# A change to a kernel

A Trainium2 kernel in Tile for eight cores. Each change is traced through the code before it is run; then its result is given, and at the end why.

## The inputs

From the reference program:

~~~python
kernel_name = 'mk_adaln_d1_jaxref_r4_48d38d'
~~~

The reference program's inputs, by name, type and shape, before any split over the cores:

~~~text
L0_attn_x: bfloat16 [4, 1024, 256]
L0_attn_w_qkv: bfloat16 [768, 256]
L0_attn_b_qkv: bfloat16 [768]
L0_attn_w_o: bfloat16 [256, 256]
L0_attn_b_o: bfloat16 [256]
L0_ffn_gate_weight: bfloat16 [32, 256]
L0_ffn_e_score_correction_bias: bfloat16 [32]
L0_ffn_experts_gate_up: bfloat16 [32, 256, 256]
L0_ffn_experts_down: bfloat16 [32, 256, 128]
L0_ffn_shared_gate_w: bfloat16 [256, 256]
L0_ffn_shared_up_w: bfloat16 [256, 256]
L0_ffn_shared_down_w: bfloat16 [256, 256]
L0_c: bfloat16 [4, 256]
L0_wmod: bfloat16 [256, 1536]
~~~

## The kernel

This version passes the check below.

~~~python
import concourse.tile as tile
from concourse import mybir, bass
AF = mybir.ActivationFunctionType
ALU = mybir.AluOpType
AX = mybir.AxisListType
BF = mybir.dt.bfloat16
F16 = mybir.dt.float16
F32 = mybir.dt.float32
F32R = mybir.dt.float32r
B8 = ("core_a", "core_b", "hbm")
def input_shard_spec():
    return {
        "L0_attn_x": (("core_a", "core_b"), None, None),
        "L0_attn_w_qkv": ("hbm", None),
        "L0_attn_b_qkv": ("hbm",),
        "L0_c": (("core_a", "core_b"), None),
    }
def kernel(tc, ins, outs):
    nc = tc.nc
    x_d = ins["L0_attn_x"]
    with (
        tc.sbuf_pool(name="cst", bufs=1) as cst,
        tc.sbuf_pool(name="wrk", bufs=2) as wrk,
        tc.psum_pool(name="psS", bufs=2) as psS,
        tc.psum_pool(name="psG", bufs=3) as psG,
        tc.psum_pool(name="psO", bufs=1) as psO,
        tc.tile_pool(name="drm", bufs=2, space=bass.MemoryType.DRAM) as drm,
    ):
        x_sb = wrk.tile([128, 8, 256], BF, name="x_sb", tag="xs", bufs=1)
        xv = x_d[0].rearrange("(t p) d -> p t d", p=128)
        nc.scalar.dma_start(out=x_sb[:, 0:4, :], in_=xv[:, 0:4, :])
        nc.sync.dma_start(out=x_sb[:, 4:8, :], in_=xv[:, 4:8, :])
        c_col = cst.tile([128, 2], BF, name="c_col")
        nc.scalar.dma_start(out=c_col[:], in_=ins["L0_c"][0].rearrange("(k p) -> p k", p=128))
        wmod = cst.tile([128, 2, 1536], BF, name="wmod")
        wmv = ins["L0_wmod"][:].rearrange("(k p) n -> p k n", p=128)
        nc.sync.dma_start(out=wmod[:, :, 0:512], in_=wmv[:, :, 0:512])
        wqT = cst.tile([128, 2, 384], BF, name="wqT")
        nc.sync.dma_start_transpose(wqT[:], ins["L0_attn_w_qkv"][:])
        b_all = cst.tile([128, 384], BF, name="b_all")
        nc.gpsimd.dma_start(out=b_all[:], in_=ins["L0_attn_b_qkv"][:].rearrange("(o n) -> o n", o=1).broadcast_to([128, 384]))
        nc.sync.dma_start(out=wmod[:, :, 512:1536], in_=wmv[:, :, 512:1536])
        bo_b = cst.tile([128, 256], BF, name="bo_b")
        nc.gpsimd.dma_start(out=bo_b[:], in_=ins["L0_attn_b_o"][:].rearrange("(o n) -> o n", o=1).broadcast_to([128, 256]))
        eb_b = cst.tile([128, 32], BF, name="eb_b")
        nc.gpsimd.dma_start(out=eb_b[:], in_=ins["L0_ffn_e_score_correction_bias"][:].rearrange("(o n) -> o n", o=1).broadcast_to([128, 32]))
        xo = cst.tile([128, 4, 256], BF, name="xo")
        pid = nc.gpsimd.partition_id()
        nc.gpsimd.dma_start(out=xo[:], in_=x_d[0, bass.ds((pid % 2) * 512, 512), :].rearrange("(k p) d -> p k d", p=128))
        woT = cst.tile([128, 2, 256], BF, name="woT")
        nc.sync.dma_start_transpose(woT[:], ins["L0_attn_w_o"][:])
        gtT = cst.tile([128, 2, 32], BF, name="gtT")
        nc.sync.dma_start_transpose(gtT[:], ins["L0_ffn_gate_weight"][:])
        guT = cst.tile([128, 2, 34 * 256], BF, name="guT")
        dnT = cst.tile([128, 34 * 256], BF, name="dnT")
        guf = ins["L0_ffn_experts_gate_up"][:].rearrange("e i h -> (e i) h")
        dnf = ins["L0_ffn_experts_down"][:].rearrange("e o i -> (e o) i")
        for e in range(2):
            nc.sync.dma_start_transpose(guT[:, :, (32 + e) * 256:(32 + e) * 256 + 128], ins["L0_ffn_shared_gate_w"][e * 128:(e + 1) * 128, :])
            nc.sync.dma_start_transpose(guT[:, :, (32 + e) * 256 + 128:(33 + e) * 256], ins["L0_ffn_shared_up_w"][e * 128:(e + 1) * 128, :])
        nc.sync.dma_start_transpose(dnT[:, 32 * 256:34 * 256].rearrange("p (a f) -> p a f", a=2), ins["L0_ffn_shared_down_w"][:])
        for q in range(4):
            nc.sync.dma_start_transpose(guT[:, :, q * 2048:(q + 1) * 2048], guf[q * 2048:(q + 1) * 2048, :])
            nc.sync.dma_start_transpose(dnT[:, q * 2048:(q + 1) * 2048].rearrange("p (a f) -> p a f", a=1), dnf[q * 2048:(q + 1) * 2048, :])
        ones = cst.tile([128, 512], BF, name="ones")
        idf = cst.tile([128, 128], F32, name="idf")
        wq = cst.tile([128, 2, 8, 32], F32R, name="wq")
        wk = cst.tile([128, 2, 8, 32], F32R, name="wk")
        wv = cst.tile([128, 2, 8, 16], BF, name="wv")
        E = cst.tile([128, 128], BF, name="E")
        onesf = cst.tile([128, 1], F32, name="onesf")
        eps = cst.tile([128, 1], F32, name="eps")
        tiny = cst.tile([128, 1], F32, name="tiny")
        mhalf = cst.tile([128, 1], F32, name="mhalf")
        OY = psO.tile([128, 512], F32, name="OY")
        Ov = OY[:, 0:136].rearrange("p (h r d) -> p h r d", h=2, r=4)
        Yv = OY[:, 256:512]
        br2 = cst.tile([1, 2, 8, 32], BF, name="br2")
        V = cst.tile([128, 8, 8, 17], F16, name="V")
        idb = cst.tile([128, 128], BF, name="idb")
        nidx = cst.tile([128, 32], F32, name="nidx")
        ec = cst.tile([128, 2], F32, name="ec")
        sc2 = cst.tile([128, 2, 2], BF, name="sc2")
        mcol = cst.tile([128, 8], F32, name="mcol")
        bcol = cst.tile([128, 5], F32, name="bcol")
        rmask = cst.tile([128, 1], F32, name="rmask")
        st = cst.tile([128, 8, 6], F32, name="st")
        mv = cst.tile([128, 8, 2], F32, name="mv")
        rstd = cst.tile([128, 8], F32, name="rstd")
        nmr = cst.tile([128, 8], F32, name="nmr")
        z = wrk.tile([128, 8, 256], F32, name="z", tag="big")
        E0 = wrk.tile([128, 4096], F32R, name="E0", tag="ev", bufs=1)
        hT = E0[:, 0:2048].rearrange("p (k n) -> p k n", k=2)
        early = [E0[:, 2048 + 512 * i:2560 + 512 * i].bitcast(F32) for i in range(4)]
        KT = cst.tile([128, 2, 1024], F32R, name="KT")
        QT = cst.tile([128, 2, 1024], F32R, name="QT")
        hq = hT.rearrange("p k (s b a) -> p k a b s", b=2, a=8)
        kmh0 = cst.tile([128, 2, 2], F32, name="kmh0")
        kmh1 = cst.tile([128, 2, 2], F32, name="kmh1")
        hT16 = wrk.tile([128, 2, 1024], F16, name="hT16", tag="big")
        def warm(n):
            wm = psG.tile([128, 512], F32, name="wm", tag="gu")
            for _ in range(n):
                nc.tensor.matmul(wm[:], lhsT=ones[:, 0:128], rhs=ones[:], start=True, stop=True)
        def mod_cols(g):
            pm = psG.tile([128, 512], F32, name="pm", tag="gu")
            for n in range(4):
                blk = 6 * g + n
                for k in range(2):
                    nc.tensor.matmul(pm[:, 2 * n:2 * n + 2], lhsT=wmod[:, k, blk * 128:(blk + 1) * 128], rhs=sc2[:, k, :], start=(k == 0), stop=(k == 1))
            yield
            mtmp = wrk.tile([128, 8], F32, name="mtmp")
            nc.vector.tensor_copy(mtmp[:], pm[:, :8])
            mt = mtmp[:].rearrange("p (n t) -> p n t", t=2)
            nc.vector.tensor_tensor(mcol[:, 4 * g:4 * g + 4], mt[:, :, 0], mt[:, :, 1], op=ALU.add)
            nc.vector.tensor_scalar(mcol[:, 4 * g + 2:4 * g + 4], mcol[:, 4 * g + 2:4 * g + 4], 1.0, None, op0=ALU.add)
        def bn(t):
            nc.vector.bn_stats(st[:, t, :], x_sb[:, t, :])
        def aggr(hf):
            for t in range(4 * hf, 4 * hf + 4):
                nc.vector.bn_aggr(mv[:, t, :], st[:, t, :])
            h4 = slice(4 * hf, 4 * hf + 4)
            nc.scalar.activation(rstd[:, h4], mv[:, h4, 1], AF.Ln, bias=eps[:])
            nc.scalar.activation(rstd[:, h4], rstd[:, h4], AF.Exp, scale=-0.5)
        def set_nmr(hf):
            h4 = slice(4 * hf, 4 * hf + 4)
            nc.vector.scalar_tensor_tensor(nmr[:, h4], in0=mv[:, h4, 0], scalar=-1.0, in1=rstd[:, h4], op0=ALU.mult, op1=ALU.mult)
        def set_z(t, eng):
            if eng == "a":
                nc.scalar.activation(z[:, t, :], x_sb[:, t, :], AF.Identity, scale=rstd[:, t:t + 1], bias=nmr[:, t:t + 1])
            else:
                nc.vector.tensor_scalar(z[:, t, :], x_sb[:, t, :], rstd[:, t:t + 1], nmr[:, t:t + 1], op0=ALU.mult, op1=ALU.add)
        def tr_z(hf):
            pz = psS.tile([128, 2, 512], F32, name="pz", tag="S")
            for i in range(4):
                for k in range(2):
                    nc.tensor.transpose(pz[:, k, i * 128:(i + 1) * 128], z[:, 4 * hf + i, k * 128:(k + 1) * 128], idf[:])
            return pz
        def set_hT(hf, pz):
            sl = slice(hf * 512, hf * 512 + 512)
            nc.scalar.activation(hT[:, 0, sl], pz[:, 0, :], AF.Identity, scale=mcol[:, 2:3], bias=mcol[:, 0:1])
            nc.vector.tensor_scalar(hT[:, 1, sl], pz[:, 1, :], mcol[:, 3:4], mcol[:, 1:2], op0=ALU.mult, op1=ALU.add)
            nc.gpsimd.tensor_copy(hT16[:, :, sl], hT[:, :, sl])
        def key_range(kmh):
            km = wrk.tile([128, 2], F32, name="km")
            nc.vector.tensor_tensor(km[:, 0:1], kmh[:, 0, 0:1], kmh[:, 0, 1:2], op=ALU.max)
            nc.vector.tensor_tensor(km[:, 1:2], kmh[:, 1, 0:1], kmh[:, 1, 1:2], op=ALU.min)
            nc.vector.tensor_tensor(km[:], km[:], km[:], op=ALU.mult)
            Ek = wrk.tile([128, 2, 128], BF, name="Ek")
            for i in range(2):
                nc.vector.tensor_scalar(Ek[:, i, :], E[:], km[:, i:i + 1], km[:, i:i + 1], op0=ALU.mult, op1=ALU.mult)
            return Ek
        def mm_k(qd, hf):
            pk = psG.tile([128, 512], F32, name="pk", tag="gu")
            for k in range(2):
                nc.tensor.matmul(pk[:], lhsT=wk[:, k, qd * 4:qd * 4 + 4, :], rhs=hT[:, k, hf * 512:hf * 512 + 512], start=(k == 0), stop=(k == 1))
            return pk
        def mm_q(qd, hf):
            pq = psG.tile([128, 512], F32, name="pq", tag="gu")
            for r2 in range(2):
                o = pq[:].rearrange("p (a b s) -> p a b s", a=4, b=2)[:, :, r2, :]
                for k in range(2):
                    nc.tensor.matmul(o, lhsT=wq[:, k, qd * 4:qd * 4 + 4, :], rhs=hq[:, k, hf * 4:hf * 4 + 4, r2, :], start=(k == 0), stop=(k == 1))
            return pq
        def q_act(hf, pq):
            q_sb, q2 = early[hf], early[2 + hf]
            nc.scalar.activation(q_sb, pq[:], AF.Identity, bias=bcol[:, 0:1])
            nc.scalar.activation(q2, q_sb, AF.Square)
            q4 = wrk.tile([128, 3, 512], BF, name="q4")
            nc.scalar.activation(q4[:, 2, :], q2, AF.Square)
            return q_sb, q4
        def q_split(q_sb, q4):
            nc.vector.scalar_tensor_tensor(q4[:, 0, :], in0=q_sb, scalar=0.0, in1=q4[:, 2, :], op0=ALU.is_gt, op1=ALU.mult)
            nc.gpsimd.tensor_tensor(q4[:, 1, :], q4[:, 2, :], q4[:, 0, :], op=ALU.subtract)
        def calc_c(hf, q4, Ek):
            pc = psG.tile([128, 512], F32, name="pc", tag="gu")
            for i in range(2):
                nc.tensor.matmul(pc[:], lhsT=Ek[:, i, :], rhs=q4[:, i, :], start=(i == 0), stop=(i == 1))
            c1 = early[2 + hf]
            nc.scalar.activation(c1, pc[:], AF.Ln, bias=tiny[:])
            nc.scalar.activation(c1, c1, AF.Exp, scale=0.25)
            return c1
        def set_QT(qd, hf, c1, q_sb):
            nc.vector.scalar_tensor_tensor(QT[:, qd, hf * 512:hf * 512 + 512], in0=c1, scalar=rmask[:], in1=q_sb, op0=ALU.mult, op1=ALU.add)
        def mm_v(g):
            pv = psG.tile([128, 4, 8, 16], F32, name="pv", tag="gu")
            for i in range(4):
                t = 4 * g + i
                for k in range(2):
                    nc.tensor.matmul(pv[:, i], lhsT=hT16[:, k, t * 128:(t + 1) * 128], rhs=wv[:, k, :, :], start=(k == 0), stop=(k == 1))
            return pv
        bva = b_all[:].rearrange("p (h c) -> p h c", c=48)
        bv4 = bva[:, :, 32:48].rearrange("p (o h) c -> p o h c", o=1).broadcast_to([128, 4, 8, 16])
        def set_V(g, pv):
            nc.vector.tensor_tensor(V[:, 4 * g:4 * g + 4, :, 0:16], pv[:], bv4, op=ALU.add)
        wqv = wqT[:].rearrange("p k (h c) -> p k h c", c=48)
        brv = b_all[0:1].rearrange("o (h c) -> o h c", c=48)
        with tc.manual_schedule(engines={mybir.EngineType.PE, mybir.EngineType.Activation, mybir.EngineType.DVE}):
            nc.vector.memset(ones[:], 1.0)
            warm(22)
            nc.vector.memset(idf[:], 0.0)
            nc.gpsimd.affine_select(out=idf[:], in_=idf[:], pattern=[[-1, 128]], compare_op=ALU.not_equal, fill=1.0, base=0, channel_multiplier=1)
            nc.vector.memset(E[:], 0.0)
            nc.gpsimd.memset(wk[:].bitcast(F32), 0.0)
            nc.gpsimd.memset(wq[:].bitcast(F32), 0.0)
            nc.gpsimd.memset(br2[:], 0.0)
            nc.gpsimd.memset(br2[:, 1, :, 16:17], -1.0)
            for t_, v_ in ((onesf, 1.0), (eps, 1e-5), (tiny, 1e-19), (mhalf, -0.5)):
                nc.vector.memset(t_[:], v_)
            for i in range(4):
                nc.vector.memset(E[32 * i:32 * i + 16, 32 * i + 16:32 * i + 17], 1.0)
            nc.vector.memset(OY[:], 0.0)
            nc.scalar.preload_act_table_set("natural_log_exp_and_others")
            for k in range(2):
                nc.gpsimd.tensor_copy(wk[:, k, :, 0:16], wqv[:, k, :, 16:32])
            for k in range(2):
                nc.gpsimd.tensor_scalar(wq[:, k, :, 0:16], wqv[:, k, :, 0:16], 0.25, 0.0, op0=ALU.mult, op1=ALU.add)
            nc.gpsimd.tensor_scalar(br2[:, 0, :, 0:16], brv[:, :, 0:16], 0.25, 0.0, op0=ALU.mult, op1=ALU.add)
            nc.gpsimd.tensor_copy(br2[:, 1, :, 0:16], brv[:, :, 16:32])
            for k in range(2):
                nc.gpsimd.tensor_copy(wv[:, k, :, :], wqv[:, k, :, 32:48])
            nc.scalar.activation(ec[:], c_col[:], AF.Exp, scale=-1.0)
            bn(0)
            bn(1)
            nc.vector.tensor_scalar(ec[:], ec[:], 1.0, None, op0=ALU.add)
            bn(2)
            nc.vector.reciprocal(ec[:], ec[:])
            bn(3)
            aggr(0)
            nc.vector.tensor_tensor(ec[:], ec[:], c_col[:], op=ALU.mult)
            bn(4)
            nc.vector.tensor_copy(sc2[:, :, 0], ec[:])
            set_nmr(0)
            nc.vector.tensor_tensor(sc2[:, :, 1], ec[:], sc2[:, :, 0], op=ALU.subtract)
            mc = mod_cols(0)
            next(mc)
            set_z(0, "a")
            set_z(1, "v")
            bn(5)
            set_z(2, "a")
            set_z(3, "v")
            pz0 = tr_z(0)
            bn(6)
            bn(7)
            aggr(1)
            for _ in mc:
                pass
            set_nmr(1)
            pb = psG.tile([128, 512], F32, name="pb", tag="gu")
            for n in range(4):
                qk, qd = n // 2, n % 2
                nc.tensor.matmul(pb[:, n:n + 1], lhsT=br2[:, qk, qd * 4:qd * 4 + 4, :], rhs=ones[0:1, 0:1], start=True, stop=True)
            nc.tensor.matmul(pb[:, 4:5], lhsT=E[:], rhs=ones[:, 0:1], start=True, stop=True)
            set_z(4, "a")
            set_z(5, "v")
            set_z(6, "a")
            set_z(7, "v")
            set_hT(0, pz0)
            pz1 = tr_z(1)
            nc.vector.tensor_copy(bcol[:], pb[:, :5])
            nc.vector.tensor_scalar(rmask[:], bcol[:, 4:5], 1.0 / 16, None, op0=ALU.mult)
            set_hT(1, pz1)
            pks = [mm_k(0, 0)]
            nc.scalar.activation(KT[:, 0, 0:512], pks[0][:], AF.Identity, bias=bcol[:, 2:3])
            pks.append(mm_k(0, 1))
            nc.scalar.activation(KT[:, 0, 512:1024], pks[1][:], AF.Identity, bias=bcol[:, 2:3])
            pq0 = mm_q(0, 0)
            q0 = q_act(0, pq0)
            for hf in range(2):
                sl = slice(hf * 512, hf * 512 + 512)
                nc.vector.tensor_reduce(kmh0[:, 0, hf:hf + 1], KT[:, 0, sl], axis=AX.X, op=ALU.max)
                nc.vector.tensor_reduce(kmh0[:, 1, hf:hf + 1], KT[:, 0, sl], axis=AX.X, op=ALU.min)
                if hf == 0:
                    pq1 = mm_q(0, 1)
            warm(2)
            q_split(*q0)
            Ek0 = key_range(kmh0)
            c1 = calc_c(0, q0[1], Ek0)
            set_QT(0, 0, c1, q0[0])
            pv0 = mm_v(0)
            q1 = q_act(1, pq1)
            set_V(0, pv0)
            nc.gpsimd.memset(V[:, :, :, 16:17], 1.0)
            pv1 = mm_v(1)
            set_V(1, pv1)
            q_split(*q1)
            c1 = calc_c(1, q1[1], Ek0)
            set_QT(0, 1, c1, q1[0])
        nc.gpsimd.tensor_copy(idb[:], idf[:])
        nc.gpsimd.iota(nidx[:], pattern=[[-1, 32]], base=0, channel_multiplier=0, allow_small_or_imprecise_dtypes=True)
        nc.gpsimd.tensor_scalar(nidx[:], nidx[:], 1e-30, 0.0, op0=ALU.mult, op1=ALU.add)
        KTs = cst.tile([128, 2, 1024], F32R, name="KTs")
        QTs = cst.tile([128, 2, 1024], F32R, name="QTs")
        def prep():
            mc = mod_cols(1)
            next(mc)
            yield
            for _ in mc:
                pass
            gtr = cst.tile([128, 2, 32], F32R, name="gtr")
            nc.gpsimd.tensor_copy(gtr[:], gtT[:])
            scb = wrk.tile([128, 2, 2, 128], BF, name="scb", bufs=1)
            for k in range(2):
                for j in range(2):
                    nc.gpsimd.tensor_scalar(scb[:, k, j, :], ones[:, 0:128], sc2[:, k, j:j + 1], 0.0, op0=ALU.mult, op1=ALU.add)
            yield
            gab = []
            for n, off in ((0, 512), (1, 1280)):
                pg = psG.tile([128, 512], F32, name="pg", tag="gu")
                for k in range(2):
                    for j in range(2):
                        nc.tensor.matmul(pg[:, :256], lhsT=scb[:, k, j, :], rhs=wmod[:, k, off:off + 256], start=(k + j == 0), stop=(k + j == 2))
                yield
                gr = wrk.tile([128, 256], F32, name="gr", bufs=1)
                nc.vector.tensor_copy(gr[:], pg[:, :256])
                sg = wrk.tile([128, 256], F32, name="sg", bufs=1)
                nc.vector.tensor_scalar(sg[:], gr[:], 0.0, 2.0, op0=ALU.is_ge, op1=ALU.mult)
                ab = wrk.tile([128, 256], F32, name="ab", bufs=1)
                nc.vector.tensor_scalar(ab[:], gr[:], -1.0, 0.25, op0=ALU.mult, op1=ALU.max)
                yield
                nc.vector.tensor_tensor(ab[:], ab[:], gr[:], op=ALU.max)
                gt = cst.tile([128, 256], F32, name=f"g{n}")
                nc.vector.scalar_tensor_tensor(gt[:], in0=sg[:], scalar=-1.0, in1=ab[:], op0=ALU.add, op1=ALU.mult)
                gab.append(gt)
                yield
            wo2 = cst.tile([128, 2, 256], F32R, name="wo2")
            for k in range(2):
                nc.gpsimd.tensor_tensor(wo2[:, k, :], woT[:, k, :], gab[0][:], op=ALU.mult)
            gabo = wrk.tile([128, 256], F32, name="gabo", bufs=1)
            nc.gpsimd.tensor_tensor(gabo[:], gab[0][:], bo_b[:], op=ALU.mult)
            for k in range(4):
                nc.gpsimd.tensor_tensor(xb[:, k, :], xo[:, k, :], gabo[:], op=ALU.add)
            sml.update(gtr=gtr, gb=gab[1], wo2=wo2)
        def prep_q1():
            for hf in range(2):
                sl = slice(hf * 512, hf * 512 + 512)
                pk = mm_k(1, hf)
                yield
                nc.vector.tensor_scalar(KT[:, 1, sl], pk[:], bcol[:, 3:4], None, op0=ALU.add)
                yield
                nc.vector.tensor_reduce(kmh1[:, 0, hf:hf + 1], KT[:, 1, sl], axis=AX.X, op=ALU.max)
                yield
                nc.vector.tensor_reduce(kmh1[:, 1, hf:hf + 1], KT[:, 1, sl], axis=AX.X, op=ALU.min)
            qs = []
            for hf in range(2):
                pq = mm_q(1, hf)
                yield
                q_sb, q2 = early[hf], early[2 + hf]
                nc.vector.tensor_scalar(q_sb, pq[:], bcol[:, 1:2], None, op0=ALU.add)
                yield
                nc.gpsimd.tensor_tensor(q2, q_sb, q_sb, op=ALU.mult)
                q4 = wrk.tile([128, 3, 512], BF, name="q4")
                nc.gpsimd.tensor_tensor(q4[:, 2, :], q2, q2, op=ALU.mult)
                qs.append((q_sb, q4))
            yield
            Ek1 = key_range(kmh1)
            yield
            yield
            for q in qs:
                q_split(*q)
                yield
            yield
            for hf, (q_sb, q4) in enumerate(qs):
                c1 = calc_c(hf, q4, Ek1)
                yield
                set_QT(1, hf, c1, q_sb)
            swap(1)
        def swap(qd):
            for T, Ts in ((KT, KTs), (QT, QTs)):
                for g in range(2):
                    nc.sync.dma_start(out=Ts[64 * g:64 * g + 64, qd, :].bitcast(F32), in_=T[64 - 64 * g:128 - 64 * g, qd, :].bitcast(F32))
        sml = {}
        xb = cst.tile([128, 4, 256], F32, name="xb")
        mine = cst.tile([128, 4, 256], BF, name="mine")
        den = cst.tile([128, 4, 2, 8], F32, name="den")
        x1s = cst.tile([128, 4, 256], F32, name="x1s")
        def out_proj(p, a):
            pa = psG.tile([128, 512], F32, name="pa", tag="gu")
            for h in range(2):
                nc.tensor.transpose(pa[:, h * 128:(h + 1) * 128], a[:, h].rearrange("p r d -> p (r d)"), idf[:])
            aT = wrk.tile([128, 2, 2, 64], F32R, name="aT")
            nc.vector.tensor_copy(aT[:].rearrange("p b h s -> p h b s"), pa[:, :256].rearrange("p (h b s) -> p h b s", h=2, b=2))
            po = psG.tile([128, 512], F32, name="po", tag="gu")
            for r2 in range(2):
                nc.tensor.matmul(po[:, :256], lhsT=aT[:, r2].rearrange("p h s -> p (h s)"), rhs=sml["wo2"][:, r2, :], start=(r2 == 0), stop=(r2 == 1))
            nc.vector.tensor_tensor(x1s[:, p, :], po[:, :256], xb[:, p, :], op=ALU.add)
        def S_emit(u):
            p, hf = u // 8, u // 4 % 2
            qd = p // 2
            S = [psS.tile([128, 1024], F32, name="S", tag="S") for _ in range(2)]
            Ps = []
            sl = slice(hf * 512, hf * 512 + 512)
            for g in range(2):
                t = 2 * (u % 4) + g
                for h in range(2):
                    if p == 0 or g == 0:
                        b, K, Q = 64 * (p % 2) + 32 * h, KT, QT
                    else:
                        b, K, Q = 64 * (1 - p % 2) + 32 * h, KTs, QTs
                    nc.tensor.matmul(S[g][:, h * 512:h * 512 + 512], lhsT=K[b:b + 32, qd, t * 128:(t + 1) * 128], rhs=Q[b:b + 32, qd, sl], start=True, stop=True)
            for g in range(2):
                P = wrk.tile([128, 2, 512], BF, name="P", bufs=4)
                nc.scalar.activation(P[:].rearrange("p a b -> p (a b)"), S[g][:], AF.Exp)
                Ps.append(P)
            return Ps
        def AV_emit(u, Ps):
            p = u // 8
            for g in range(2):
                t = 2 * (u % 4) + g
                for h in range(2):
                    for r in range(4):
                        nc.tensor.matmul(Ov[:, h, r, :], lhsT=Ps[g][:, h, r * 128:(r + 1) * 128], rhs=V[:, t, 2 * p + h, :],
                                         start=False, stop=(t == 7), skip_group_check=True)
        avals = {}
        def half_end(p, hf):
            if hf == 0:
                avals[p] = wrk.tile([128, 2, 8, 16], F32, name="a")
            a = avals[p]
            oc = wrk.tile([128, 2, 4, 17], F32, name="oc")
            nc.vector.tensor_copy(oc[:], Ov)
            nc.vector.memset(OY[:, 0:136], 0.0)
            nc.gpsimd.tensor_copy(den[:, p, hf, :].rearrange("p (h r) -> p h r", h=2), oc[:, :, :, 16])
            rec = wrk.tile([128, 2, 4], F32, name="rec")
            nc.vector.reciprocal(rec[:], oc[:, :, :, 16])
            for h in range(2):
                nc.vector.tensor_tensor(a[:, h, 4 * hf:4 * hf + 4, :], oc[:, h, :, 0:16],
                                        rec[:, h].rearrange("p (r o) -> p r o", o=1).broadcast_to([128, 4, 16]), op=ALU.mult)
        chunk = {}
        def chain(p):
            a = avals[p]
            yield "S"
            pa = psG.tile([128, 512], F32, name="pa", tag="gu")
            for h in range(2):
                nc.tensor.transpose(pa[:, h * 128:(h + 1) * 128], a[:, h].rearrange("p r d -> p (r d)"), idf[:])
            yield "W"
            aT = wrk.tile([128, 2, 2, 64], F32R, name="aT")
            nc.vector.tensor_copy(aT[:].rearrange("p b h s -> p h b s"), pa[:, :256].rearrange("p (h b s) -> p h b s", h=2, b=2))
            yield "S"
            x1 = x1s[:, p, :]
            po = psG.tile([128, 512], F32, name="po", tag="gu")
            for r2 in range(2):
                nc.tensor.matmul(po[:, :256], lhsT=aT[:, r2].rearrange("p h s -> p (h s)"), rhs=sml["wo2"][:, r2, :], start=(r2 == 0), stop=(r2 == 1))
            yield "W"
            nc.vector.tensor_tensor(x1, po[:, :256], xb[:, p, :], op=ALU.add)
            yield
            s6 = wrk.tile([128, 6], F32, name="s6")
            nc.vector.bn_stats(s6[:], x1)
            yield
            m2 = wrk.tile([128, 2], F32, name="m2")
            nc.vector.bn_aggr(m2[:], s6[:])
            yield
            ve = wrk.tile([128, 1], F32, name="ve")
            nc.vector.tensor_scalar(ve[:], m2[:, 1:2], 1e-5, None, op0=ALU.add)
            rs = wrk.tile([128, 1], F32, name="rs")
            nc.gpsimd.tensor_tensor(rs[:], ve[:], mhalf[:], op=ALU.pow)
            yield "W"
            z2 = wrk.tile([128, 256], F32, name="z2")
            nc.vector.tensor_scalar(z2[:], x1, m2[:, 0:1], rs[:], op0=ALU.subtract, op1=ALU.mult)
            yield "S"
            pz2 = psG.tile([128, 512], F32, name="pz2", tag="gu")
            h2r = wrk.tile([128, 2, 128], F32R, name="h2r")
            h2 = wrk.tile([128, 2, 128], BF, name="h2")
            for k in range(2):
                nc.tensor.transpose(pz2[:, k * 128:(k + 1) * 128], z2[:, k * 128:(k + 1) * 128], idf[:])
            yield "W"
            for k in range(2):
                nc.vector.tensor_scalar(h2r[:, k, :], pz2[:, k * 128:(k + 1) * 128], mcol[:, 6 + k:7 + k], mcol[:, 4 + k:5 + k], op0=ALU.mult, op1=ALU.add)
            nc.gpsimd.tensor_copy(h2[:], h2r[:])
            chunk[p] = dict(h2=h2)
            yield "S"
            pr = psG.tile([128, 512], F32, name="pr", tag="gu")
            for k in range(2):
                nc.tensor.matmul(pr[:, :32], lhsT=h2r[:, k, :], rhs=sml["gtr"][:, k, :], start=(k == 0), stop=(k == 1))
            sc = wrk.tile([128, 32], F32, name="sc")
            nc.scalar.activation(sc[:], pr[:, :32], AF.Exp, scale=-1.0)
            queue.extend((p, n) for n in range(17))
            yield "S"
            nc.vector.tensor_scalar(sc[:], sc[:], 1.0, None, op0=ALU.add)
            yield
            nc.vector.reciprocal(sc[:], sc[:])
            yield
            sf = wrk.tile([128, 32], F32, name="sf")
            nc.vector.tensor_tensor(sf[:], sc[:], eb_b[:], op=ALU.add)
            yield
            gs = wrk.tile([128, 8], F32, name="gs")
            nc.vector.tensor_reduce(gs[:], sf[:].rearrange("p (g e) -> p g e", e=4), axis=AX.X, op=ALU.max)
            yield
            m8 = wrk.tile([128, 8], F32, name="m8")
            nc.vector.max(m8[:], gs[:])
            yield
            gm = wrk.tile([128, 8], F32, name="gm")
            nc.vector.tensor_scalar(gm[:], gs[:], m8[:, 3:4], None, op0=ALU.is_ge)
            yield
            nc.vector.tensor_tensor(sf[:].rearrange("p (g e) -> p g e", e=4), sf[:].rearrange("p (g e) -> p g e", e=4),
                                    gm[:].rearrange("p (g o) -> p g o", o=1).broadcast_to([128, 8, 4]), op=ALU.mult)
            yield
            nc.vector.tensor_tensor(sf[:], sf[:], nidx[:], op=ALU.add)
            yield
            m8b = wrk.tile([128, 8], F32, name="m8b")
            nc.vector.max(m8b[:], sf[:])
            yield
            wsum = wrk.tile([128, 1], F32, name="wsum")
            w = wrk.tile([128, 32], F32, name="w")
            nc.vector.scalar_tensor_tensor(w[:], in0=sf[:], scalar=m8b[:, 5:6], in1=sc[:], op0=ALU.is_ge, op1=ALU.mult, accum_out=wsum[:])
            yield
            nc.vector.tensor_scalar(wsum[:], wsum[:], 1e-20, None, op0=ALU.add)
            yield
            nc.vector.reciprocal(wsum[:], wsum[:])
            yield
            cmb = wrk.tile([128, 32], BF, name="cmb")
            nc.vector.tensor_scalar(cmb[:], w[:], wsum[:], 1.25, op0=ALU.mult, op1=ALU.mult)
            yield "S"
            pt = psG.tile([128, 1024], BF, name="pt", tag="gu")
            nc.tensor.transpose(pt[:32, :128], cmb[:], idb[:])
            yield "W"
            cT = wrk.tile([32, 128], BF, name="cT")
            nc.vector.tensor_copy(cT[:], pt[:32, :128])
            cb = cbs[p % 2]
            if p < 3:
                cd = drm.tile([32, 128], BF, name="cd")
                nc.sync.dma_start(out=cd[:], in_=cT[:])
                for g in range(2):
                    nc.sync.dma_start(out=cb[:, 16 * g:16 * g + 16, :], in_=cd[16 * g:16 * g + 16, :].rearrange("(o e) t -> o e t", o=1).broadcast_to([128, 16, 128]))
                timers.append([p, 6.5])
            else:
                yield "S"
                for g in range(8):
                    pcb = psG.tile([128, 4, 128], F32, name="pcb", tag="gu")
                    for e in range(4):
                        nc.tensor.matmul(pcb[:, e, :], lhsT=idb[0:32, 4 * g + e:4 * g + e + 1].broadcast_to([32, 128]), rhs=cT[:], start=True, stop=True)
                    nc.scalar.activation(cb[:, 4 * g:4 * g + 4, :], pcb[:], AF.Identity)
                    if g == 3:
                        yield "S"
            if p == 3:
                chunk[p]["cb"] = cb
        cbs = [wrk.tile([128, 32, 128], BF, name=f"cb{i}", tag="big") for i in range(2)]
        queue = []
        half = []
        pend = []
        chains = []
        stuck = [None]
        timers = []
        def drip(n=1):
            for _ in range(n):
                if not chains or stuck[0] == "S":
                    return
                stuck[0] = next(chains[0], "E")
                if stuck[0] == "E":
                    chains.pop(0)
                    stuck[0] = None
        def hop():
            if stuck[0] == "S":
                stuck[0] = None
                drip()
        def pair(p, n):
            j = ([16] + list(range(16)))[n]
            h2 = chunk[p]["h2"]
            G = psG.tile([128, 2, 2, 128], F32, name="G", tag="gu")
            for gu in range(2):
                for e in range(2):
                    for k in range(2):
                        o = (2 * j + e) * 256 + gu * 128
                        nc.tensor.matmul(G[:, gu, e, :], lhsT=guT[:, k, o:o + 128], rhs=h2[:, k, :], start=(k == 0), stop=(k == 1))
            th = wrk.tile([128, 256], BF, name="th", bufs=3)
            g2 = G[:, 0].rearrange("p e t -> p (e t)")
            nc.scalar.activation(th[:], g2, AF.Tanh, scale=0.5)
            w1 = wrk.tile([128, 256], BF, name="w1", bufs=3)
            nc.vector.scalar_tensor_tensor(w1[:], in0=th[:], scalar=1.0, in1=g2, op0=ALU.add, op1=ALU.mult)
            half.append((p, n, j, G, w1))
        def second():
            p, n, j, G, w1 = half.pop(0)
            u2 = G[:, 1].rearrange("p e t -> p (e t)")
            w2 = wrk.tile([128, 256], BF, name="w2", bufs=12)
            nc.vector.tensor_tensor(w2[:], w1[:], u2, op=ALU.mult)
            hand(p, n, j, w2[:])
        def hand(p, n, j, w2):
            hc = wrk.tile([128, 256], BF, name="hc", bufs=6)
            if j < 16:
                cb = cbs[p % 2]
                weigh.append(lambda: nc.gpsimd.tensor_tensor(hc[:], w2, cb[:, 2 * j:2 * j + 2, :].rearrange("p e t -> p (e t)"), op=ALU.mult))
            else:
                weigh.append(lambda: nc.gpsimd.tensor_scalar(hc[:], w2, 0.5, 0.0, op0=ALU.mult, op1=ALU.add))
            pend.append([p, n, j, hc, 0])
        weigh = []
        def weights(most=2):
            k = 0
            for q in pend:
                if q[4] == 0 and weigh and (q[1] == 0 or "cb" in chunk[q[0]]) and k < most:
                    weigh.pop(0)()
                    q[4] = 1
                    k += 1
                elif q[4] == 0:
                    break
                else:
                    q[4] += 1
        def down():
            p, n, j, hc, _ = pend.pop(0)
            for e in range(2):
                nc.tensor.matmul(Yv, lhsT=hc[:, e * 128:(e + 1) * 128], rhs=dnT[:, (2 * j + e) * 256:(2 * j + e + 1) * 256], start=False, stop=(n == 16 and e == 1), skip_group_check=True)
            if n == 16:
                yg = wrk.tile([128, 256], F32, name="yg")
                nc.vector.tensor_tensor(yg[:], Yv, sml["gb"][:], op=ALU.mult)
                if p < 3:
                    nc.vector.memset(Yv, 0.0)
                nc.gpsimd.tensor_tensor(mine[:, p, :], yg[:], x1s[:, p, :], op=ALU.add)
        def downs(most, age=4):
            for _ in range(most):
                if pend and pend[0][4] >= age and pend[0][1] < 16:
                    down()
        def last_down():
            if pend and pend[0][4] >= 3 and pend[0][1] == 16:
                down()
                return True
        def moe_step(dt):
            for t in timers:
                t[1] -= dt
            while timers and timers[0][1] <= 0:
                p, _ = timers.pop(0)
                chunk[p]["cb"] = True
            if queue and len(pend) + len(half) < 12 and all("cb" in chunk[q] for q in {v[0] for v in pend + half} - {queue[0][0]}):
                pair(*queue.pop(0))
            if len(half) > 1 or (half and not queue):
                second()
            weights()
        def quad_step():
            for t in timers:
                t[1] -= 1.6
            while timers and timers[0][1] <= 0:
                p, _ = timers.pop(0)
                chunk[p]["cb"] = True
            if queue and len(weigh) < 6 and len(pend) < 11 and all("cb" in chunk[q] for q in {v[0] for v in pend} - {queue[0][0]}):
                take = [queue.pop(0)]
                if take[0][1] > 0 and queue and queue[0][0] == take[0][0]:
                    take.append(queue.pop(0))
                p = take[0][0]
                h2 = chunk[p]["h2"]
                js = [([16] + list(range(16)))[n] for _, n in take]
                ex = [2 * j + e for j in js for e in range(2)]
                w = 128 * len(ex)
                G = psS.tile([128, 2, 512], F32, name="G4", tag="S")
                for gu in range(2):
                    for i, e in enumerate(ex):
                        for k in range(2):
                            o = e * 256 + gu * 128
                            nc.tensor.matmul(G[:, gu, i * 128:(i + 1) * 128], lhsT=guT[:, k, o:o + 128], rhs=h2[:, k, :], start=(k == 0), stop=(k == 1))
                tw = wrk.tile([128, 2, 512], BF, name="tw", tag="P", bufs=4)
                th, w1 = tw[:, 0], tw[:, 1]
                nc.scalar.activation(th[:, :w], G[:, 0, :w], AF.Tanh, scale=0.5)
                nc.vector.scalar_tensor_tensor(w1[:, :w], in0=th[:, :w], scalar=1.0, in1=G[:, 0, :w], op0=ALU.add, op1=ALU.mult)
                drip(1)
                w2 = wide[len(wide_used) % 4]
                wide_used.append(0)
                nc.vector.tensor_tensor(w2[:, :w], w1[:, :w], G[:, 1, :w], op=ALU.mult)
                for (_, n), j in zip(take, js):
                    i = 256 * take.index((p, n))
                    hand(p, n, j, w2[:, i:i + 256])
            weights(4)
        pr0 = prep()
        pr1 = prep_q1()
        swap(0)
        with tc.manual_schedule(engines={mybir.EngineType.PE, mybir.EngineType.Activation, mybir.EngineType.DVE}):
            Ps = {0: S_emit(0)}
            for u in range(32):
                if u + 1 < 32:
                    Ps[u + 1] = S_emit(u + 1)
                end = last_down()
                if end:
                    moe_step(1.3)
                    moe_step(1.3)
                drip(2)
                AV_emit(u, Ps.pop(u))
                if u < 15:
                    for _ in range(2):
                        next(pr1, None)
                if u % 4 == 3:
                    half_end(u // 8, u // 4 % 2)
                hop()
                drip(5)
                if not end:
                    moe_step(1.3)
                    moe_step(1.3)
                downs(3)
                if u < 7:
                    next(pr0, None)
                    next(pr0, None)
                if u % 8 == 7:
                    chains.append(chain(u // 8))
                hop()
            while half:
                second()
            wt = wrk.tile([128, 4, 512], BF, name="wt", tag="xs", bufs=1)
            wide = [wt[:, i] for i in range(4)]
            wide_used = []
            while chains or queue or pend:
                last_down()
                drip(6)
                quad_step()
                downs(4, 3)
                hop()
        every = wrk.tile([128, 4, 8, 256], BF, name="every", tag="ev", bufs=1)
        ov = outs[0][:].rearrange("b s d -> (b s) d").rearrange("(r k p) f -> p k r f", r=8, k=4)
        with tc.collective(replica_groups=[list(range(8))], shared_outs=[every[:]], sems=4) as cc:
            for k in range(4):
                cc.remote_dma_broadcast_einops(every[:, k], mine[:, k], remote_sem=cc.sems[k], repeat="R p f -> S p R f")
            for k in range(4):
                cc.wait_inc(cc.sems[k], 16, acquire=[every[:, k]])
        for k in range(4):
            nc.sync.dma_start(out=ov[:, k], in_=every[:, k])
~~~

## The check

Each version is built for the chip and then run in the instruction-level simulator with its race detector on. The run must end, and the outputs must be finite and agree with the reference within bounds. A version can fail by a data race, a semaphore race, a deadlock, NaN or inf, wrong values, a read of memory that it has not written, or a refusal by the build. The simulator fills memory that was never written with NaN and refuses most reads of bytes that still belong to an earlier tile. Tile gives a tile its slot at its first write; tiles of one tag take their slots in the order in which the code first writes them, while other ready work may be reordered; a deadlock over slots is found when the kernel is built. The race detector takes semaphore waits and drains, with what follows from them, as order. Queue order serves between TensorE's matmuls and transposes, except in the row-tile case below; on another engine it does not order a compute instruction's write after an earlier compute instruction's read, whatever the distance. It also counts as data races, when nothing orders them, two engines on one PSUM bank and 32-partition quadrant, reads included; two matmuls from different row tiles of one tiling mode into one bank and quadrant; and two Pool instructions in which different Q7 cores both read or both write the same 16 partitions, the cores being counted from each operand's start partition. A wait on an engine's compute instruction covers its earlier compute instructions. Most reads of SBUF or PSUM bytes last written under another tensor's name are refused, padding included.

## Change 1, to the kernel above

~~~diff
--- before.py
+++ after.py
@@ -7,6 +7,8 @@
 F16 = mybir.dt.float16
 F32 = mybir.dt.float32
 F32R = mybir.dt.float32r
+DEN_LO = 1e3
+DEN_HI = 2.5e30
 B8 = ("core_a", "core_b", "hbm")
 def input_shard_spec():
     return {
@@ -426,7 +428,7 @@
                 nc.vector.tensor_tensor(a[:, h, 4 * hf:4 * hf + 4, :], oc[:, h, :, 0:16],
                                         rec[:, h].rearrange("p (r o) -> p r o", o=1).broadcast_to([128, 4, 16]), op=ALU.mult)
         chunk = {}
-        def chain(p):
+        def chain(p, redo=False):
             a = avals[p]
             yield "S"
             pa = psG.tile([128, 512], F32, name="pa", tag="gu")
@@ -459,21 +461,24 @@
             yield "S"
             pz2 = psG.tile([128, 512], F32, name="pz2", tag="gu")
             h2r = wrk.tile([128, 2, 128], F32R, name="h2r")
-            h2 = wrk.tile([128, 2, 128], BF, name="h2")
+            h2 = chunk[p]["h2"] if redo and p not in done else wrk.tile([128, 2, 128], BF, name="h2")
             for k in range(2):
                 nc.tensor.transpose(pz2[:, k * 128:(k + 1) * 128], z2[:, k * 128:(k + 1) * 128], idf[:])
             yield "W"
             for k in range(2):
                 nc.vector.tensor_scalar(h2r[:, k, :], pz2[:, k * 128:(k + 1) * 128], mcol[:, 6 + k:7 + k], mcol[:, 4 + k:5 + k], op0=ALU.mult, op1=ALU.add)
             nc.gpsimd.tensor_copy(h2[:], h2r[:])
-            chunk[p] = dict(h2=h2)
+            if not redo:
+                chunk[p] = dict(h2=h2)
+            chunk[p]["h2"] = h2
             yield "S"
             pr = psG.tile([128, 512], F32, name="pr", tag="gu")
             for k in range(2):
                 nc.tensor.matmul(pr[:, :32], lhsT=h2r[:, k, :], rhs=sml["gtr"][:, k, :], start=(k == 0), stop=(k == 1))
             sc = wrk.tile([128, 32], F32, name="sc")
             nc.scalar.activation(sc[:], pr[:, :32], AF.Exp, scale=-1.0)
-            queue.extend((p, n) for n in range(17))
+            if not redo:
+                queue.extend((p, n) for n in range(17))
             yield "S"
             nc.vector.tensor_scalar(sc[:], sc[:], 1.0, None, op0=ALU.add)
             yield
@@ -516,7 +521,7 @@
             cT = wrk.tile([32, 128], BF, name="cT")
             nc.vector.tensor_copy(cT[:], pt[:32, :128])
             cb = cbs[p % 2]
-            if p < 3:
+            if p < 3 and not redo:
                 cd = drm.tile([32, 128], BF, name="cd")
                 nc.sync.dma_start(out=cd[:], in_=cT[:])
                 for g in range(2):
@@ -531,7 +536,7 @@
                     nc.scalar.activation(cb[:, 4 * g:4 * g + 4, :], pcb[:], AF.Identity)
                     if g == 3:
                         yield "S"
-            if p == 3:
+            if p == 3 and not redo:
                 chunk[p]["cb"] = cb
         cbs = [wrk.tile([128, 32, 128], BF, name=f"cb{i}", tag="big") for i in range(2)]
         queue = []
@@ -580,7 +585,7 @@
                 weigh.append(lambda: nc.gpsimd.tensor_tensor(hc[:], w2, cb[:, 2 * j:2 * j + 2, :].rearrange("p e t -> p (e t)"), op=ALU.mult))
             else:
                 weigh.append(lambda: nc.gpsimd.tensor_scalar(hc[:], w2, 0.5, 0.0, op0=ALU.mult, op1=ALU.add))
-            pend.append([p, n, j, hc, 0])
+            pend.append([p, n, j, hc, 0, w2])
         weigh = []
         def weights(most=2):
             k = 0
@@ -594,15 +599,105 @@
                 else:
                     q[4] += 1
         def down():
-            p, n, j, hc, _ = pend.pop(0)
+            p, n, j, hc, _, _ = pend.pop(0)
             for e in range(2):
                 nc.tensor.matmul(Yv, lhsT=hc[:, e * 128:(e + 1) * 128], rhs=dnT[:, (2 * j + e) * 256:(2 * j + e + 1) * 256], start=False, stop=(n == 16 and e == 1), skip_group_check=True)
             if n == 16:
-                yg = wrk.tile([128, 256], F32, name="yg")
-                nc.vector.tensor_tensor(yg[:], Yv, sml["gb"][:], op=ALU.mult)
-                if p < 3:
-                    nc.vector.memset(Yv, 0.0)
-                nc.gpsimd.tensor_tensor(mine[:, p, :], yg[:], x1s[:, p, :], op=ALU.add)
+                finish(p)
+        def finish(p):
+            yg = wrk.tile([128, 256], F32, name="yg")
+            nc.vector.tensor_tensor(yg[:], Yv, sml["gb"][:], op=ALU.mult)
+            if p < 3:
+                nc.vector.memset(Yv, 0.0)
+            nc.gpsimd.tensor_tensor(mine[:, p, :], yg[:], x1s[:, p, :], op=ALU.add)
+            done.add(p)
+        done = set()
+        def check_den():
+            ok = wrk.tile([128, 64], F32, name="ok", bufs=1)
+            dv = den[:].rearrange("p a b c -> p (a b c)")
+            nc.vector.tensor_scalar(ok[:], dv, DEN_LO, None, op0=ALU.is_ge)
+            cnt = wrk.tile([128, 1], F32, name="cnt", bufs=1)
+            nc.vector.scalar_tensor_tensor(ok[:], in0=dv, scalar=DEN_HI, in1=ok[:], op0=ALU.is_le, op1=ALU.mult, accum_out=cnt[:])
+            yield
+            pn = psG.tile([128, 512], F32, name="pn", tag="gu")
+            nc.tensor.matmul(pn[0:1, 0:1], lhsT=cnt[:], rhs=onesf[:], start=True, stop=True)
+            yield
+            nc.vector.tensor_scalar(bad[:], pn[0:1, 0:1], -1.0, 8192.0, op0=ALU.mult, op1=ALU.add)
+        bad = cst.tile([1, 1], mybir.dt.int32, name="bad")
+        def exact_attention(p):
+            qd = p // 2
+            a = wrk.tile([128, 2, 8, 16], F32, name="a")
+            avals[p] = a
+            for h in range(2):
+                b = 64 * (p % 2) + 32 * h
+                for r in range(8):
+                    S = psS.tile([128, 1024], F32, name="Sx", tag="S")
+                    for n in range(2):
+                        nc.tensor.matmul(S[:, n * 512:n * 512 + 512], lhsT=QT[b:b + 16, qd, r * 128:(r + 1) * 128],
+                                         rhs=KT[b:b + 16, qd, n * 512:n * 512 + 512], start=True, stop=True)
+                    mx = wrk.tile([128, 1], F32, name="mx")
+                    nc.vector.tensor_reduce(mx[:], S[:], axis=AX.X, op=ALU.max)
+                    nc.vector.tensor_scalar(mx[:], mx[:], -1.0, None, op0=ALU.mult)
+                    P = wrk.tile([128, 1024], BF, name="Px", tag="P", bufs=4)
+                    nc.scalar.activation(P[:], S[:], AF.Exp, bias=mx[:])
+                    pT = psG.tile([128, 1024], BF, name="pT", tag="gu")
+                    for t in range(8):
+                        nc.tensor.transpose(pT[:, t * 128:(t + 1) * 128], P[:, t * 128:(t + 1) * 128], idb[:])
+                    PT = wrk.tile([128, 1024], BF, name="PTx", tag="P", bufs=4)
+                    nc.vector.tensor_copy(PT[:], pT[:])
+                    po = psG.tile([128, 512], F32, name="pox", tag="gu")
+                    for t in range(8):
+                        nc.tensor.matmul(po[:, 0:17], lhsT=PT[:, t * 128:(t + 1) * 128], rhs=V[:, t, 2 * p + h, :], start=(t == 0), stop=(t == 7))
+                    rx = wrk.tile([128, 1], F32, name="rx")
+                    nc.vector.reciprocal(rx[:], po[:, 16:17])
+                    nc.vector.tensor_scalar(a[:, h, r, :], po[:, 0:16], rx[:], None, op0=ALU.mult)
+        def redo_pair(p, n, w2, hc):
+            j = ([16] + list(range(16)))[n]
+            h2 = chunk[p]["h2"]
+            G = psG.tile([128, 2, 2, 128], F32, name="G", tag="gu")
+            for gu in range(2):
+                for e in range(2):
+                    for k in range(2):
+                        o = (2 * j + e) * 256 + gu * 128
+                        nc.tensor.matmul(G[:, gu, e, :], lhsT=guT[:, k, o:o + 128], rhs=h2[:, k, :], start=(k == 0), stop=(k == 1))
+            tw = wrk.tile([128, 2, 512], BF, name="tw", tag="P", bufs=4)
+            th, w1 = tw[:, 0, 0:256], tw[:, 1, 0:256]
+            g2, u2 = (G[:, i].rearrange("p e t -> p (e t)") for i in range(2))
+            nc.scalar.activation(th, g2, AF.Tanh, scale=0.5)
+            nc.vector.scalar_tensor_tensor(w1, in0=th, scalar=1.0, in1=g2, op0=ALU.add, op1=ALU.mult)
+            if w2 is None:
+                w2 = tw[:, 0, 256:512]
+            nc.vector.tensor_tensor(w2, w1, u2, op=ALU.mult)
+            if hc is None:
+                hc = tw[:, 1, 256:512]
+            elif hc is False:
+                return
+            if j < 16:
+                nc.gpsimd.tensor_tensor(hc, w2, cbs[p % 2][:, 2 * j:2 * j + 2, :].rearrange("p e t -> p (e t)"), op=ALU.mult)
+            else:
+                nc.gpsimd.tensor_scalar(hc, w2, 0.5, 0.0, op0=ALU.mult, op1=ALU.add)
+            return hc
+        def redo():
+            assert not half and not chains
+            nc.vector.memset(Yv, 0.0)
+            current = min(set(range(4)) - done)
+            for p in range(4):
+                exact_attention(p)
+                for _ in chain(p, True):
+                    pass
+                flying = {v[1]: v for v in pend if v[0] == p}
+                for n in range(17):
+                    if n in flying:
+                        v = flying[n]
+                        redo_pair(p, n, v[5], v[3][:] if v[4] else False)
+                    elif (p, n) not in queue:
+                        assert p <= current
+                        j = ([16] + list(range(16)))[n]
+                        hc = redo_pair(p, n, None, None)
+                        for e in range(2):
+                            nc.tensor.matmul(Yv, lhsT=hc[:, e * 128:(e + 1) * 128], rhs=dnT[:, (2 * j + e) * 256:(2 * j + e + 1) * 256], start=False, stop=(n == 16 and e == 1), skip_group_check=True)
+                if p in done:
+                    finish(p)
         def downs(most, age=4):
             for _ in range(most):
                 if pend and pend[0][4] >= age and pend[0][1] < 16:
@@ -691,12 +786,24 @@
             wt = wrk.tile([128, 4, 512], BF, name="wt", tag="xs", bufs=1)
             wide = [wt[:, i] for i in range(4)]
             wide_used = []
-            while chains or queue or pend:
+            test = check_den()
+            def tail():
                 last_down()
                 drip(6)
                 quad_step()
                 downs(4, 3)
                 hop()
+            while chains:
+                tail()
+                next(test, None)
+            for _ in test:
+                pass
+        flag = nc.values_load(bad[0:1, 0:1], min_val=0, max_val=8192)
+        with tc.If(flag > 0):
+            redo()
+        with tc.manual_schedule(engines={mybir.EngineType.PE, mybir.EngineType.Activation, mybir.EngineType.DVE}):
+            while queue or pend:
+                tail()
         every = wrk.tile([128, 4, 8, 256], BF, name="every", tag="ev", bufs=1)
         ov = outs[0][:].rearrange("b s d -> (b s) d").rearrange("(r k p) f -> p k r f", r=8, k=4)
         with tc.collective(replica_groups=[list(range(8))], shared_outs=[every[:]], sems=4) as cc:
~~~

### Trace

1. Hunks in order.
 - Constants `DEN_LO`, `DEN_HI`.
 - `chain` gains `redo`: it can reuse `chunk[p]["h2"]` (tag h2, 2 slots), keeps the dict, skips the queue extension, and takes the matmul broadcast of `cT` into `cbs[p % 2]` for every p.
 - `pend` entries gain a sixth field `w2`; `down` unpacks six.
 - `finish` is split out, and `done` is added.
 - `check_den` is new (tiles ok, cnt, bad; psG tile pn).
 - `exact_attention` is new (psS tag S, psG tag gu, wrk tag P, mx, rx, a).
 - `redo_pair` and `redo` are new.
 - The last loop is split around `values_load` and `tc.If`.

2. `check_den` operands. `den` is [128,4,2,8], so 64 values per partition and 8192 in all, which matches the constant. All eight (p, hf) blocks are written by `half_end` before u = 31 ends, so the whole tile is written before the read. `ok` is written by the first `tensor_scalar`, then read and rewritten by an op of the form the kernel already uses for `w`/`wsum`. `pn[0:1, 0:1]` is a float32 matmul of `cnt` with `onesf`, and `onesf` is memset to 1.0. The counts are small integers, so 8192 minus the sum is exact and lies in 0..8192. VectorE reads PSUM and writes SBUF int32, which is legal.

3. Does the branch run? Row 16 of KT is -1 and row 16 of QT is c, so the denominator is the sum of exp(s - c) over 1024 keys. With small logits it falls just under 1024, and with moderate ones below 1000. The input scale is not printed, so either path is possible and both have to hold.

4. Could the h2 slots jam? If p=2 and p=3 were both unfinished, `redo` of p=0 would need a third h2 slot. The chain's yields decide this.
 - chain(2) is appended at u=23. Its twelfth yield (queue extension) falls in u=26, and it ends in u=29. Its 6.5 timer loses 2.6 per u, giving "cb" in u=31.
 - About 11 pieces of p=2 are issued by then.
 - Tail trip 1: chain(3) stops at its first S; about 6 lambdas wait, so there is no new quad; 4 are weighed.
 - Trips 2 to 4 take n=11..16, and the hop of trip 4 extends the queue for p=3.
 - Trip 5 takes n=0 of p=3 alone. Trip 6 takes n=1,2.
 - Trip 7: `last_down()` meets n=16 of p=2 and finishes it.
 - Trips 7 to 9 run yields 21 to 28 and the end of chain(3).
 At exit `done` is {0,1,2}, with two trips to spare. Only chunk 3 holds an h2 slot, so the new tiles for p = 0, 1, 2 rotate through the other.

5. Asserts. `half` was drained by `while half: second()` and `chains` is empty. `current` is 3, so `assert p <= current` holds for every p.

6. Could hc slots block the branch? A weighed hc whose `down` comes after the If keeps its slot, and more than 6 would stop the build. "cb" for p=3 is set in the final `hop`, after that trip's `weights(4)`, so only n=0 of p=3 had been weighed, and it was downed around trip 7. Pending are n=1..6, unweighed. Their `v[4]` is 0, so `redo_pair` receives `False` and rewrites only w2; the later lambdas read it.

7. Wide slots. n=1..6 use three of the four `wt` slices, each at its own 256-column offset. The redo writes them in ascending n, the order in which they were filled. Nothing is overwritten that is still needed.

8. Accumulation in Yv. `redo` zeroes Yv. For p = 0, 1, 2 all 17 pieces are neither flying nor queued, so each is summed with `start=False`; `finish` writes `mine` and zeroes Yv again. For p = 3 only n=0 is summed, n=1..6 stay in `pend`, and n=7..16 stay in `queue`. The Trainium skill's PSUM page says VectorE writes leave the written-bits alone and zero is the safe seed, so adding onto zero is right whichever way a bit stands.

9. `exact_attention` values. Rows b..b+15 of KT and QT leave out row 16, so S is the unshifted logit; the row maximum is then subtracted in the Exp bias. Query columns r*128 for r = 0..7 match `a[:, h, 4*hf+r]` in the normal path, and key order t*128 matches `V[:, t, 2*p+h, :]`. Column 16 of V is 1.0, giving the denominator.

10. `exact_attention` banks. b takes 0, 32, 64 and 96, legal row starts. Each Sx tile has one row tile. Can the next row tile meet it in the same bank? The slot is released only after VectorE's reduce and ScalarE's Exp, which follow those matmuls, so the semaphore wait orders the two. VectorE and ScalarE on one Sx bank are ordered by `mx`; on G they are ordered by `th`. pT is 1024 bf16 = one 2 KiB bank, in the input dtype as transposes require. PSUM stays at 4 + 3 + 1 banks.

11. Redone chain. `cbs` is rewritten in order 0, 1, 0, 1 and ends with p=3 in `cbs[1]`, which the later lambdas read. `chunk[3]` keeps both "cb" and the same h2 tile. `x1s` is rewritten from the new `a`; `xb`, `wo2` and `gtr` are resident. Pool operands all start at partition 0, so the Q7 shares match.

12. Space. Px, PTx and tw are 2048 bytes each, as the existing P slots are. New tags add well under 1 KiB per partition. A rough sum of about 207,400 bytes stands against about 212,800.

13. The join after the If. The tail finds the same Python lists on either path, and `redo` neither pops nor appends to them. Tile supplies the waits for the branch. Exp and Tanh appear inside it, and Tanh after it; the skill's activation-table page says the back end places table loads per block.

14. Weighing. No race, slot jam or wrong index follows from the printed lines. The riskiest access is the new h2 tile for finished chunks with 2 slots; `done` containing 2 by trip 7 closes it. Next is rewriting w2 of flying pieces, closed by `v[4]` being 0. Remaining doubt lies in how the builder treats tiles whose lifetimes cross the branch. The forecast is a pass.

Verdict before the run: it passes the check (chance of passing: 73 in 100).

### Result

The version passed the check.

## Why change 1 passed

A near version deadlocked:

~~~text
concourse.bass_interp.DeadlockException: Deadlock detected!
Tile h2_1940 (needed by I-1955, InstTensorCopy from kernel.py::470) is waiting for a slot of tag 'h2' (without tag= or offset=, a tile's tag is its name) of pool 'wrk' (bufs=2); all of that tag's slots are held by h2_1343, h2_833.
If the tiles on a line above must be live at the same time, raise bufs= for their tag or give some of them another tag.
Core 0, ins I-2157, InstMatmult from kernel.py::567 deadlocked waiting for instruction I-1955, InstTensorCopy from kernel.py::470 to complete in instruction I-2157
[cut]
~~~

From that version to this one:

~~~diff
--- before.py
+++ after.py
@@ -8,5 +8,5 @@
 F32 = mybir.dt.float32
 F32R = mybir.dt.float32r
-DEN_LO = 8.7e-27
+DEN_LO = 1e3
 DEN_HI = 2.5e30
 B8 = ("core_a", "core_b", "hbm")
@@ -462,5 +462,5 @@
             pz2 = psG.tile([128, 512], F32, name="pz2", tag="gu")
             h2r = wrk.tile([128, 2, 128], F32R, name="h2r")
-            h2 = chunk[p]["h2"] if redo else wrk.tile([128, 2, 128], BF, name="h2")
+            h2 = chunk[p]["h2"] if redo and p not in done else wrk.tile([128, 2, 128], BF, name="h2")
             for k in range(2):
                 nc.tensor.transpose(pz2[:, k * 128:(k + 1) * 128], z2[:, k * 128:(k + 1) * 128], idf[:])
@@ -471,4 +471,5 @@
             if not redo:
                 chunk[p] = dict(h2=h2)
+            chunk[p]["h2"] = h2
             yield "S"
             pr = psG.tile([128, 512], F32, name="pr", tag="gu")
~~~

The place most likely to break is the `h2` tag, which has two slots for four chunks. A slot is freed only after its tile's last access. In the near version `h2 = chunk[p]["h2"] if redo else ...` made the redo code write and read every chunk's original tile again after the main loop. The tiles of chunks 0 and 1 therefore had to stay live until then.

The message fits. The blocked instruction is the copy `nc.gpsimd.tensor_copy(h2[:], h2r[:])`, for `h2_1940`, while `h2_1343` and `h2_833` hold both slots. By order these are likely chunks 2, 1 and 0. The stuck matmul I-2157 is likely the one in `pair` that reads the new `h2`. Tile found this while building, so it would happen whichever way the flag went and no program reached a chip.

The passing version adds `and p not in done`. A finished chunk gets a new tile in the redo, and its old one ends with its last ordinary read. `chunk[p]["h2"] = h2` makes `redo_pair` read the new tile. Only the unfinished chunk 3 keeps its original tile across the branch, which leaves one slot for the new tiles of chunks 0, 1 and 2 in turn. The deciding rule, release after the last access, comes from the slot message and the code.

The trace in hindsight. Step 4 decided it: only chunk 3 is unfinished when `while chains` exits, so one of two `h2` slots rotates. Its yield counts stand: the queue is extended before the twelfth yield, chain(2) ends in u=29, chain(3) passes 28 yields and ends in trip 9. Step 14 named the right access and its guard, without describing what reusing finished chunks' tiles would do. Its piece counts do not stand. By the end of u=31 only n=0..6 of p=2 are issued, seven pieces and not about 11, and four lambdas wait. So trip 1 does take a quad, n=7 and 8. Trips 2 to 5 take n=9..16, trip 6 takes n=0 of p=3, and `last_down()` finishes p=2 in trip 8, not 7. That leaves one trip to spare, not two, and step 14 repeats the wrong trip. The state at the exit is still the one that step 4 gave. Step 12's rough sum recounts to about the same. Step 3 rested on an input scale that is not printed; the result does not show whether the branch ran. The build settles the doubt about tile lifetimes across the branch; if the flag was zero, the redo arithmetic was not run.

To carry over. When a change adds later code that reuses tiles from a rotating tag, count how many original tiles must then stay live at once against `bufs`. The count applies at build time even if the later code sits in a branch that may not run.
